# Graph layer with edge messages, normalised nodes and four diffusion hops

A Trainium2 kernel in raw Bass, and a series of changes to it. Each change is traced through the code, then its result is given.

The kernel first sorts edge codes and derives row numbers, then runs an edge phase of 49 steps that gathers node rows, forms gated messages and scatter-adds them into `agg`. A node phase of 66 chunks combines `x` with `agg`, normalises each row and stores it in `x1`. Four hops then gather rows, form running sums on the vector engine, scale them into `us` store them in `u[h]` (hops 0 to 2) and add them into the `total` tables (hops 1 to 3). An output phase adds the last table to twice `x1`, normalises again and writes `out`. Within a Block the engines are ordered only by counted semaphores over tiles with one to four slots.

## The inputs

The reference program's inputs, by name, type and shape:

~~~text
x: float32 [50000, 128]
src: int32 [25000]
dst: int32 [25000]
edge_attr3_4x1: float32 [25000, 4, 1]
edge_attr_70: float32 [25000, 70]
L0_gnn_Wf: float32 [449, 128]
L0_gnn_bf: float32 [128]
L0_gnn_Wq: float32 [128, 128]
L0_gnn_Wk: float32 [128, 128]
L0_gnn_Wa: float32 [128, 1]
L0_gnn_Wu: float32 [128, 128]
L0_gnn_bu: float32 [128]
~~~

## The kernel

This version passes the check below. Parts that the changes do not touch are left out, as marked.

~~~python
from contextlib import ExitStack
import concourse.bass as bass
from concourse import mybir
F32 = mybir.dt.float32
F16 = mybir.dt.float16
I32 = mybir.dt.int32
ALU = mybir.AluOpType
ACT = mybir.ActivationFunctionType
N = 50000
E = 25000
D = 128
H = 4
HF = D // H
EF = 65
Q = 4
ST = Q * 128
NS = -(-E // ST)
NT = NS * Q
NP = NT * 128
HALF = NT // 2
TAIL = E - (NT - 1) * 128
ZP, ZR = 96, 11
ROWS = NS * ZP * ZR
assert ROWS >= N + ST
AW = D + 4
XW = D + 1
EPS = 1e-5
C = 392
M = 128 * C
XROW = M
ZROW = M + 128
UR = ZROW + 8
B = 8
NB = C // B
SN = 512
SHIFT = 15
BIAS = 256
EP, EC = 125, 200
PAD_CODE = (N + BIAS) << SHIFT
PAD = 2.0 ** ((PAD_CODE >> 23) - 127) * (1 + (PAD_CODE & 0x7FFFFF) / 2.0 ** 23)
HI = 98
HG = 4
NHG = 2 * EC // HG
R = 6
NCH = (N // 128) // R
NMAIN = NCH * R * 128
NREST = N - NMAIN
FLIPS = {k: 2 if k == 9 else 1 for k in range(1, 17)}
def sort_before(k):
    return 1 + sum(FLIPS[i] + 2 * i + (2 if i >= 10 else 0) for i in range(1, k))
def build(nc, x, src, dst, e_in, ea_in, Wf, bf, Wq, Wk, Wa, Wu, bu, out):
    key_rows = nc.dram_tensor("key_rows", (NP,), I32).ap()
    agg = nc.dram_tensor("agg", (ROWS, AW), F32).ap()
    x1 = nc.dram_tensor("x1", (N, XW), F32).ap()
    edge_d = nc.dram_tensor("edge_d", (E, 8), F32).ap()
    sorted_d = nc.dram_tensor("sorted_d", (128 * SN,), F32).ap()
    row_of = nc.dram_tensor("row_of", (HI * 512,), I32).ap()
    u = [nc.dram_tensor(f"u{i}", (UR, D), F32).ap() for i in range(3)]
    total = [nc.dram_tensor(f"total{i}", (UR, D), F32).ap() for i in range(3)]
    with ExitStack() as ctx:
        def sb(name, shape, dt=F32, stage=None):
            return (stage or ctx).enter_context(nc.sbuf_tensor(name, shape, dt))
        def sem(name):
            return ctx.enter_context(nc.semaphore(name))
        bank = [ctx.enter_context(nc.psum_tensor(f"bank{i}", [128, 512], F32)) for i in range(8)]
        ident = sb("ident", [128, 128])
        pos = sb("pos", [128, ST])
        part = sb("part", [128, Q])
        after = sb("after", [128, 128])
        ones = sb("ones", [128, ST])
        first_row = sb("first_row", [128, 128])
        eps_t = sb("eps_t", [128, 1])
        key = sb("key", [128, 2 * NT])
        node_idx = sb("node_idx", [128, 2 * NT], I32)
        spare = sb("spare", [128, Q])
        before = sb("before", [128, Q, ST])
        attr = [sb(f"attr{i}", [128, Q, EF + 1]) for i in range(3)]
        za = [sb(f"za{i}", [128, Q, AW]) for i in range(2)]
        junk = sb("junk", [128, Q, ST])
        keyf = sb("keyf", [128, C])
        edge_id = sb("edge_id", [128, C], I32)
        cont = sb("cont", [128, C])
        in_first = sb("in_first", [128, C])
        is_end = sb("is_end", [128, C])
        first_idx = sb("first_idx", [128, 1], I32)
        chain = sb("chain", [128, 128])
        far_i = sb("far_i", [128, C], I32)
        far_row = sb("far_row", [128, C], I32)
        wt = sb("wt", [128, C, H])
        inv = sb("inv", [128, C, H])
        inv_first = sb("inv_first", [128, H])
        cross_sum = sb("cross_sum", [128, D])
# ... lines 93 to 144 left out
        dec_set, key0_done = sem("dec_set"), sem("key0_done")
        def sorted_rows(at):
            return sorted_d[at:at + M].rearrange("(p c) -> p c", c=C)
        with nc.Block() as block:
            @block.gpsimd
            def _(g):
                g.iota(id_i[:, :, :], [[0, 2], [1, EC]], base=0, channel_multiplier=EC).then_inc(iota_done, 1)
                g.iota(pos_i[:, :], [[1, ST]], base=0, channel_multiplier=0).then_inc(iota_done, 1)
                g.iota(part_i[:, :], [[128, Q]], base=0, channel_multiplier=1).then_inc(iota_done, 1)
                for d in range(2):
                    g.iota(rows_i[:, d, 1, :], [[1, 128]], base=N + (Q - 1) * 128,
                           channel_multiplier=0).then_inc(pads_set, 1)
            @block.sync
            def _(sp):
# ... lines 159 to 192 left out
                sp.dma_start(sorted_d[0:128 * SN].rearrange("(p c) -> p c", c=SN), srt[0][:, :]
                             ).then_inc(srt_out, 16)
                sp.wait_ge(srt_out, 16)
                sp.dma_start(code[:, :], sorted_rows(0).bitcast(I32)).then_inc(code_in, 16)
                sp.wait_ge(row_set, 1)
                sp.dma_start(row_of.rearrange("(p c) -> p c", c=512), row_i[:, :]).then_inc(row_out, 16)
                with nc.allow_non_contiguous_dma(reason="one word a row"):
                    sp.dma_start(x1[0:97 * 512, D:XW].rearrange("(p c) o -> p (c o)", c=512),
                                 row_i[0:97, :].bitcast(F32)).then_inc(row_out, 16)
                    sp.dma_start(x1[97 * 512:N, D:XW].rearrange("(p c) o -> p (c o)", p=1),
                                 row_i[97:98, 0:N - 97 * 512].bitcast(F32)).then_inc(row_out, 16)
                sp.wait_ge(row_out, 16 * 3)
                sp.dma_start(fin_idx[:, :], row_of[0:NMAIN].rearrange("(p k) -> p k", p=128)).then_inc(row_out, 16)
                sp.dma_start(fin_rest[:, :], row_of[NMAIN:N].rearrange("(p o) -> p o", o=1)).then_inc(row_out, 16)
                sp.wait_ge(row_out, 16 * 5)
                sp.wait_ge(edge_out, 16)
                sp.wait_ge(key_rows_out, 32)
                sp.wait_ge(code_in, 16)
            @block.scalar
            def _(act):
                act.wait_ge(zero_set, 1)
                for s in range(NS):
                    act.dma_start(agg[s * ZP * ZR:(s + 1) * ZP * ZR, :].rearrange("(p r) w -> p (r w)", p=ZP),
                                  zero[:, :]).then_inc(agg_zeroed, 16)
                for t in (*u, total[2]):
                    act.dma_start(t[ZROW:UR, :], zero[0:UR - ZROW, 0:D]).then_inc(agg_zeroed, 16)
                act.wait_ge(agg_zeroed, (NS + 4) * 16)
            @block.tensor
            def _(pe):
                pe.wait_ge(rows_f_set, 1)
                pe.wait_ge(const_set, 2)
                for i in range(4):
                    t = pe.transpose(bank[0][:, i * HALF:(i + 1) * HALF], rows_f[:, i, :], ident[0:HALF, 0:HALF])
                t.then_inc(key_t_done, 1)
                pe.wait_ge(w_in, 176)
                pe.transpose(bank[1][:, 0:128], wqk[:, 0, :], ident[:, :])
                pe.transpose(bank[1][:, 128:256], wqk[:, 1, :], ident[:, :]).then_inc(w_t, 1)
                pe.wait_ge(w_tc, 2)
                pe.matmul(bank[2][:, 0:128], wqk_t[:, 0, :], wqk_t[:, 1, :], start=True, stop=True).then_inc(w_m, 1)
                def turn(of, to, n):
                    pe.wait_ge(srt_set, n)
                    for i in range(4):
                        c = slice(i * 128, (i + 1) * 128)
                        t = pe.transpose(to[:, c], of[:, c], ident[:, :])
                    t.then_inc(srt_turned, 1)
                for k in range(10, 17):
                    a = sum(i + (2 if i >= 10 else 0) for i in range(1, k)) % 2
                    turn(srt[a], bank[3], sort_before(k) + FLIPS[k])
                    turn(srt[(a + 1 + k - 9) % 2], bank[4], sort_before(k) + FLIPS[k] + 1 + 2 * (k - 9))
                for n in range(NHG):
                    pe.wait_ge(hot_set, n + 1)
                    for i in range(HG):
                        t = pe.matmul(bank[5][0:HI, :], hot_hi[n % 2][:, i, :], hot_lo[n % 2][:, i, :],
                                      start=(n == 0 and i == 0), stop=(n == NHG - 1 and i == HG - 1))
                    t.then_inc(counted, 1)
                pe.wait_ge(cnt_set, 2)
                pe.matmul(bank[6][0:HI, 0:1], after[0:HI, 0:HI], row_sum[:, :], start=True, stop=True
                          ).then_inc(base_done, 1)
                pe.wait_ge(dec_set, 3)
                pe.transpose(bank[7][:, 0:128], key0[:, :], ident[:, :]).then_inc(key0_done, 1)
            @block.vector
            def _(v):
# ... lines 255 to 302 left out
                v.wait_ge(key_t_done, 1)
                v.tensor_copy(key[:, :], bank[0][:, 0:2 * NT]).then_inc(key_set, 1)
                v.wait_ge(w_in, 176)
                v.tensor_tensor(w_src[:, 0, :], w_raw[:, 0, :], w_raw[:, 2, :], ALU.add).then_inc(w_set, 1)
# ... lines 307 to 317 left out
                def compare(a, s, n):
                    v.wait_ge(srt_set, n)
                    lo, hi = (srt[a][:, :].rearrange("p (g t s) -> p g t s", t=2, s=s)[:, :, i, :] for i in range(2))
                    lo_out, hi_out = (srt[1 - a][:, :].rearrange("p (g t s) -> p g t s", t=2, s=s)[:, :, i, :]
                                      for i in range(2))
                    v.tensor_tensor(lo_out, lo, hi, ALU.min).then_inc(srt_set, 1)
                    v.tensor_tensor(hi_out, lo, hi, ALU.max).then_inc(srt_set, 1)
# ... lines 325 to 410 left out
                v.wait_ge(cnt_set, 19)
                v.tensor_tensor(row_i[:, :], span_f[:, 0, :], span_r[:, 1, :], ALU.add).then_inc(row_set, 1)
                v.wait_ge(code_in, 16)
                v.tensor_scalar(edge_id[:, :], code[:, :], (1 << SHIFT) - 1, None, ALU.bitwise_and).then_inc(dec_set, 1)
# ... lines 415 to 464 left out
        with nc.Block() as block:
            @block.sync
            def _(sp):
                for s in range(NS):
                    t, par = s % 3, s % 2
                    if s >= 3:
                        sp.wait_ge(turned, s - 2)
                        sp.wait_ge(mask_set, s - 2)
                    if s == NS - 1:
                        sp.dma_start(attr[t][:, 0:Q - 1, 0:EF],
                                     ea_in[s * ST:s * ST + (Q - 1) * 128, 0:EF]
                                     .rearrange("(j p) f -> p j f", p=128)).then_inc(attr_in[t], 16)
                        sp.dma_start(attr[t][:, Q - 1, 0:EF], ea_in[0:128, 0:EF]).then_inc(attr_in[t], 16)
                        sp.wait_ge(attr_in[t], s // 3 * 16 + 32)
                        sp.dma_start(attr[t][0:TAIL, Q - 1, 0:EF], ea_in[E - TAIL:E, 0:EF]).then_inc(attr_in[t], 16)
                    else:
                        sp.dma_start(attr[t][:, :, 0:EF], ea_in[s * ST:(s + 1) * ST, 0:EF]
                                     .rearrange("(j p) f -> p j f", p=128)).then_inc(attr_in[t], 16)
                    if s >= 2:
                        sp.wait_ge(same_set, s - 1)
                        sp.wait_ge(n_earlier, s - 1)
                    sp.dma_start(key_row[par][:, :], key_rows[s * ST:(s + 1) * ST]
                                 .rearrange("(o n) -> o n", o=1).to_broadcast([128, ST])).then_inc(row_in[par], 16)
            @block.gpsimd
            def _(g):
                def scatter(s):
                    g.wait_ge(sc_done, s + 1)
                    g.wait_ge(r_copied, s + 1)
                    if s >= 1:
                        g.wait_ge(scat[(s - 1) % 2], ((s - 1) // 2 + 1) * 64)
                    for j in range(Q):
                        g.indirect_dma_start(agg[:, :], bass.IndirectOffsetOnAxis(
                            ap=sc_idx[:, s * Q + j:s * Q + j + 1], axis=0),
                            summed[s % 2][:, j, :], None, compute_op=ALU.add).then_inc(scat[s % 2], 16)
                for s in range(NS):
                    if s >= 3:
                        g.wait_ge(turned, s - 2)
                    for j in range(Q):
                        g.indirect_dma_start(xs[s % 3][:, j, :], None, x[:, :], bass.IndirectOffsetOnAxis(
                            ap=node_idx[:, s * Q + j:s * Q + j + 1], axis=0)).then_inc(x_in[s % 3], 16)
                    for j in range(Q):
                        c = NT + s * Q + j
                        g.indirect_dma_start(xd[s % 3][:, j, :], None, x[:, :], bass.IndirectOffsetOnAxis(
                            ap=node_idx[:, c:c + 1], axis=0)).then_inc(x_in[s % 3], 16)
                    if s >= 2:
                        scatter(s - 2)
                for s in (NS - 2, NS - 1):
                    scatter(s)
                for i in range(2):
                    g.wait_ge(scat[i], (NS + 1 - i) // 2 * 64)
            @block.tensor
            def _(pe):
# ... lines 517 to 527 left out
                for s in range(NS):
                    i = s % 3
                    pe.wait_ge(x_in[i], (s // 3 + 1) * 128)
                    pe.wait_ge(attr_in[i], s // 3 * 16 + (48 if s == NS - 1 else 16))
                    for j in range(Q):
                        c = slice(j * 128, (j + 1) * 128)
# ... lines 534 to 551 left out
            def _(act):
                def copy_sums(s):
                    act.wait_ge(r_done, s + 1)
                    if s >= 2:
                        act.wait_ge(scat[s % 2], s // 2 * 64)
                    act.copy(summed[s % 2][:, 0:2, :], r_bank[0][:, 0:2 * AW].rearrange("p (j w) -> p j w", j=2)
                             ).then_inc(half_copied, 1)
                    act.wait_ge(half_copied, s + 1)
                    act.copy(summed[s % 2][:, 2:4, :], r_bank[1][:, 0:2 * AW].rearrange("p (j w) -> p j w", j=2)
                             ).then_inc(r_copied, 1)
                for s in range(NS):
                    act.wait_ge(turned, s + 1)
                    if s >= 1:
                        act.wait_ge(mm_done, s)
                    act.copy(xs_t[:, :], t_src[:, :]).then_inc(turned_sb, 1)
                    act.copy(xd_t[:, :], t_dst[:, :]).then_inc(turned_sb, 1)
                    act.copy(attr_t[:, :], t_attr[0:EF + 1, :]).then_inc(turned_sb, 1)
                    act.wait_ge(neg_set, s + 1)
                    act.activation(ex[:, :], neg[:, :], ACT.Exp).then_inc(ex_set, 1)
                    if s >= 1:
                        copy_sums(s - 1)
                    act.wait_ge(logit_set, s * Q + Q)
                    act.activation(att[:, :], logit[:, :], ACT.Tanh).then_inc(att_set, 1)
                    act.wait_ge(att_set, s + 1)
                    act.activation(exp_att[:, :], att[:, :], ACT.Exp).then_inc(exp_set, 1)
                copy_sums(NS - 1)
            @block.vector
            def _(v):
                for s in range(NS):
                    i, par = s % 3, s % 2
                    tile = slice(s * Q, (s + 1) * Q)
                    v.wait_ge(attr_in[i], s // 3 * 16 + (48 if s == NS - 1 else 16))
                    v.tensor_scalar(mask[:, :], attr[i][:, :, 0], 8.0, None, ALU.is_lt).then_inc(mask_set, 1)
                    v.wait_ge(row_in[par], s // 2 * 16 + 16)
                    if s >= 2:
                        v.wait_ge(r_done, s - 1)
                    for a in range(Q):
                        t = v.tensor_scalar(same[par][:, a, :], key_row[par][:, :], key[:, s * Q + a:s * Q + a + 1],
                                            None, ALU.is_equal)
                    t.then_inc(same_set, 1)
                    v.wait_ge(mm_done, s + 1)
                    v.tensor_scalar(neg[:, :], b_h[:, :], 0.0, None, ALU.min).then_inc(neg_set, 1)
                    for a in range(Q):
                        c = (a + 1) * 128
                        t = v.scalar_tensor_tensor(junk[:, a, 0:c], key_row[par][:, 0:c], key[:, s * Q + a:s * Q + a + 1],
                                                   before[:, a, 0:c], ALU.is_equal, ALU.mult,
                                                   accum_out=earlier[:, s * Q + a:s * Q + a + 1])
                    t.then_inc(n_earlier, 1)
                    v.wait_ge(ex_set, s + 1)
                    v.scalar_tensor_tensor(act_f[:, :], b_h[:, :], 0.0, ex[:, :], ALU.max, ALU.add
                                           ).then_inc(act_set, 1)
                    v.wait_ge(act_set, s * (Q + 1) + 1)
                    v.wait_ge(mask_set, s + 1)
                    for j in range(Q):
                        c = slice(j * 128, (j + 1) * 128)
                        v.tensor_scalar(act_f[:, c], act_f[:, c], -1.0, mask[:, j:j + 1], ALU.add, ALU.mult
                                        ).then_inc(act_set, 1)
# ... lines 609 to 619 left out
                    v.wait_ge(sc_set, s * 2 + 2)
                    v.tensor_tensor(sc_idx[:, tile], sc_tmp[:, tile], key[:, tile], ALU.add).then_inc(sc_done, 1)
                    v.wait_ge(exp_set, s + 1)
                    v.tensor_copy(za[par][:, :, D], att[:, :]).then_inc(att_put, 1)
                    v.wait_ge(att_put, s + 1)
                    v.tensor_tensor(za[par][:, :, 0:D], act_f[:, :].rearrange("p (j f) -> p j f", j=Q),
# ... lines 626 to 633 left out
        e_carry = sb("e_carry", [128, H], F32, held)
        xc = [sb(f"xc{i}", [128, R * XW], F32, held) for i in range(4)]
        ag = [sb(f"ag{i}", [128, R, AW], F32, held) for i in range(4)]
        decay = sb("decay", [128, 4, R], F32, held)
        xa = sb("xa", [128, R, D], F32, held)
        xa_t = sb("xa_t", [128, R * 128], F32, held)
        res = [sb(f"res{i}", [128, R, D], F32, held) for i in range(4)]
        normed = [sb(f"normed{i}", [128, R, D], F32, held) for i in range(2)]
        stats = sb("stats", [128, R, 6], F32, held)
        mv = [sb(f"mv{i}", [128, R, 2], F32, held) for i in range(4)]
        log_v = [sb(f"log_v{i}", [128, R], F32, held) for i in range(2)]
        rstd = [sb(f"rstd{i}", [128, R], F32, held) for i in range(4)]
        shift = [sb(f"shift{i}", [128, R], F32, held) for i in range(4)]
        def shape(s):
            return (NREST, 1) if s == NCH else (128, R)
        def chunk(a, s, w):
            if s == NCH:
                return a[NMAIN:N, 0:w].rearrange("(p r) f -> p r f", r=1)
            v = a[0:NMAIN, 0:w].rearrange("(p c r) f -> p c r f", p=128, r=R)[:, s, :, :]
            return v
        def norm_sems(tag):
            return (*(sem(tag + n) for n in ("res_set", "stat_set", "mv_set", "log_set", "rstd_set", "shift_set",
                                             "normed_set")), [sem(f"{tag}written{i}") for i in range(2)])
        def moments(v, s, sems):
            P, RR = shape(s)
            res_set, stat_set, mv_set, log_set, rstd_set, shift_set, normed_set, written = sems
            v.wait_ge(res_set, s + 1)
            for r in range(RR):
                t = v.bn_stats(stats[0:P, r, :], res[s % 4][0:P, r, :])
            t.then_inc(stat_set, 1)
            v.wait_ge(stat_set, s + 1)
            for r in range(RR):
                t = v.bn_aggr(mv[s % 4][0:P, r, :], stats[0:P, r, :])
            t.then_inc(mv_set, 1)
        def root(act, s, sems):
            P, RR = shape(s)
            res_set, stat_set, mv_set, log_set, rstd_set, shift_set, normed_set, written = sems
            act.wait_ge(mv_set, s + 1)
            act.activation(log_v[s % 2][0:P, 0:RR], mv[s % 4][0:P, 0:RR, 1], ACT.Ln, bias=eps_t[0:P, 0:1]
                           ).then_inc(log_set, 1)
            act.wait_ge(log_set, s + 1)
            act.activation(rstd[s % 4][0:P, 0:RR], log_v[s % 2][0:P, 0:RR], ACT.Exp, scale=-0.5).then_inc(rstd_set, 1)
        def shifts(v, s, sems):
            P, RR = shape(s)
            res_set, stat_set, mv_set, log_set, rstd_set, shift_set, normed_set, written = sems
            v.wait_ge(rstd_set, s + 1)
            v.scalar_tensor_tensor(shift[s % 4][0:P, 0:RR], mv[s % 4][0:P, 0:RR, 0], -1.0, rstd[s % 4][0:P, 0:RR],
                                   ALU.mult, ALU.mult).then_inc(shift_set, 1)
        def scale(act, s, sems):
            P, RR = shape(s)
            res_set, stat_set, mv_set, log_set, rstd_set, shift_set, normed_set, written = sems
            act.wait_ge(shift_set, s + 1)
            if s >= 2:
                act.wait_ge(written[s % 2], s // 2 * 16)
            for r in range(RR):
                t = act.activation(normed[s % 2][0:P, r, :], res[s % 4][0:P, r, :], ACT.Identity,
                                   bias=shift[s % 4][0:P, r:r + 1], scale=rstd[s % 4][0:P, r:r + 1])
            t.then_inc(normed_set, 1)
        def put(sp, s, sems, to):
            P, RR = shape(s)
            res_set, stat_set, mv_set, log_set, rstd_set, shift_set, normed_set, written = sems
            sp.wait_ge(normed_set, s + 1)
            sp.dma_start(chunk(to, s, D), normed[s % 2][0:P, 0:RR, :]).then_inc(written[s % 2], 16)
        def xcv(slot, P, RR, w):
            return xc[slot][0:P, 0:RR * w].rearrange("p (r f) -> p r f", r=RR)
        chunk_in = [sem(f"n_chunk_in{i}") for i in range(4)]
        xa_t_set, decay_set, xa_set, xa_turned, node_mm = (sem("n_" + n) for n in (
            "xa_t_set", "decay_set", "xa_set", "xa_turned", "node_mm"))
        edge_in = sem("n_edge_in")
        wt_set, last_done = sem("n_wt_set"), sem("n_last_done")
        n_sems = norm_sems("n_")
        n_res, n_normed, n_written = n_sems[0], n_sems[6], n_sems[7]
        def halves(s):
            return 1 if s == NCH else 2
        with nc.Block() as block:
            @block.sync
            def _(sp):
                for s in range(NCH + 1):
                    P, RR = shape(s)
                    if s >= 4:
                        sp.wait_ge(n_res, s - 3)
                    sp.dma_start(xcv(s % 4, P, RR, D), chunk(x, s, D)).then_inc(chunk_in[s % 4], 16)
                    sp.dma_start(ag[s % 4][0:P, 0:RR, :], chunk(agg, s, AW)).then_inc(chunk_in[s % 4], 16)
                    if s >= 4:
                        put(sp, s - 4, n_sems, x1)
                for s in range(NCH - 3, NCH + 1):
                    put(sp, s, n_sems, x1)
                for i in range(2):
                    sp.wait_ge(n_written[i], (NCH + 2 - i) // 2 * 16)
            @block.gpsimd
            def _(g):
                for c in range(C):
                    g.indirect_dma_start(edge_s[:, c, :], None, edge_d[:, :], bass.IndirectOffsetOnAxis(
                        ap=edge_id[:, c:c + 1], axis=0)).then_inc(edge_in, 16)
                g.wait_ge(edge_in, C * 16)
            @block.scalar
            def _(act):
                act.preload_act_table_set("natural_log_exp_and_others")
                for s in range(NCH + 4):
                    if s <= NCH:
                        P, RR = shape(s)
                        act.wait_ge(chunk_in[s % 4], s // 4 * 32 + 32)
                        act.activation(decay[0:P, s % 4, 0:RR], ag[s % 4][0:P, 0:RR, D], ACT.Exp, scale=-1.0
                                       ).then_inc(decay_set, 1)
                    if 2 <= s <= NCH + 2:
                        root(act, s - 2, n_sems)
                    if s >= 3:
                        scale(act, s - 3, n_sems)
                    if s <= NCH:
                        act.wait_ge(xa_turned, s + 1)
                        if s >= 1:
                            act.wait_ge(node_mm, s)
                        b = 4 * (s % 2)
                        for h in range(halves(s)):
                            c = min(RR - 4 * h, 4) * 128
                            act.copy(xa_t[:, h * 512:h * 512 + c], bank[b + h][:, 0:c]).then_inc(xa_t_set, 1)
            @block.tensor
            def _(pe):
                for s in range(NCH + 1):
                    P, RR = shape(s)
                    b = 4 * (s % 2)
                    pe.wait_ge(xa_set, s + 1)
                    for r in range(RR):
                        t = pe.transpose(bank[b + r // 4][:, r % 4 * 128:r % 4 * 128 + P], xa[0:P, r, :],
                                         ident[0:P, 0:P])
                    t.then_inc(xa_turned, 1)
                    if s >= 2:
                        pe.wait_ge(n_res, s - 1)
                    for h in range(halves(s)):
                        c = min(RR - 4 * h, 4)
                        pe.matmul(bank[b + 2 + h][0:P, 0:c * 128], first_row[:, 0:P],
                                  bu4[:, 0:c, :].rearrange("p r f -> p (r f)"), start=True, stop=False)
                    pe.wait_ge(xa_t_set, s * 2 + halves(s))
                    for r in range(RR):
                        o = bank[b + 2 + r // 4][0:P, r % 4 * 128:r % 4 * 128 + 128]
                        t = pe.matmul(o, xa_t[:, r * 128:r * 128 + P], wu[:, :], start=False,
                                      stop=(r % 4 == 3 or r == RR - 1))
                    t.then_inc(node_mm, 1)
                pe.wait_ge(wt_set, 10)
                pe.matmul(bank[0][:, 0:H], chain[:, :], e_last[:, :], start=True, stop=True).then_inc(last_done, 1)
            @block.vector
            def _(v):
                def make_xa(s):
                    P, RR = shape(s)
# ... lines 778 to 785 left out
                def make_res(s):
                    P, RR = shape(s)
# ... lines 788 to 825 left out
                v.wait_ge(wt_set, 17)
                v.scalar_tensor_tensor(inv[:, :, :].rearrange("p c h -> p h c"), e_sum[:, :, :], 0.0, e_sum[:, :, :],
                                       ALU.is_equal, ALU.add).then_inc(wt_set, 1)
                v.wait_ge(wt_set, 18)
                v.reciprocal(inv[:, :, :], inv[:, :, :]).then_inc(wt_set, 1)
                v.wait_ge(wt_set, 19)
                for h in range(H):
                    v.tensor_tensor_reduce(junk[:, h, 0:C], inv[:, :, h], is_end[:, :], 1.0, 0.0, ALU.mult, ALU.add,
                                           inv_first[:, h:h + 1]).then_inc(wt_set, 1)
                v.wait_ge(wt_set, 23)
        held.close()
        gx = [sb(f"gx{i}", [128, B * XW], F32, held) for i in range(4)]
        zt = [sb(f"zt{i}", [128, B, D], F32, held) for i in range(2)]
        us = [sb(f"us{i}", [128, B, D], F32, held) for i in range(3)]
        tp = [sb(f"tp{i}", [128, B, D], F32, held) for i in range(3)]
        tn = [sb(f"tn{i}", [128, B, D], F32, held) for i in range(3)]
        first_u = sb("first_u", [128, D], F32, held)
        cross = sb("cross", [128, D], F32, held)
        g_in = [sem(f"h_g_in{i}") for i in range(4)]
        t_in = [sem(f"h_t_in{i}") for i in range(3)]
        u_out = [sem(f"h_u_out{i}") for i in range(3)]
        t_out = [sem(f"h_t_out{i}") for i in range(3)]
        (z_set, run_set, us_set, tn_set, row_kept, first_in, carried, x_set, x_out) = (sem("h_" + n) for n in (
            "z_set", "run_set", "us_set", "tn_set", "row_kept", "first_in", "carried", "x_set", "x_out"))
        def hop(h):
# ... lines 851 to 854 left out
            so_far = (None, u[0], total[0], total[1])[h]
            target = total[h - 1] if h else None
            done = h * NB
            run0, x0 = h * C, h * 3
            t0 = (h - 1) * NB
            def slot(b, m, n):
                return n * ((NB - 1 - b % m) // m + 1) + b // m
            def rows(t, b):
                return t[0:M, :].rearrange("(p c) f -> p c f", c=C)[:, b * B:(b + 1) * B, :]
            def outs(i, n):
                return slot(i, 3, n + 1) * 16
            def gxv(i):
                return gx[i][:, 0:B * width].rearrange("p (j f) -> p j f", j=B)
            with nc.Block() as block:
                @block.sync
                def _(sp):
                    for b in range(NB + 1):
                        if h and b < NB:
                            if b >= 3:
                                sp.wait_ge(tn_set, t0 + b - 2)
                            sp.dma_start(tp[b % 3][:, :, :], rows(so_far, b)).then_inc(t_in[b % 3], 16)
                        if b >= 1:
                            k = b - 1
                            if h:
                                sp.wait_ge(tn_set, t0 + k + 1)
                                sp.dma_start(rows(target, k), tn[k % 3][:, :, :]).then_inc(t_out[k % 3], 16)
                    sp.wait_ge(x_set, x0 + 3)
                    if h < 3:
                        sp.dma_start(u[h][XROW:XROW + 128, :], cross[:, :]).then_inc(x_out, 16)
                        for i in range(3):
                            sp.wait_ge(u_out[i], outs(i, h))
                    else:
                        sp.dma_start(target[XROW:XROW + 128, :], cross[:, :]).then_inc(x_out, 16)
                    if h:
                        for i in range(3):
                            sp.wait_ge(t_out[i], outs(i, h - 1))
                    sp.wait_ge(x_out, h * 16 + 16)
                @block.gpsimd
                def _(g):
                    for b in range(NB):
                        if b >= 4:
                            g.wait_ge(z_set, done + b - 3)
                            if h == 0:
                                g.wait_ge(row_kept, b - 3)
                        for j in range(B):
                            c = b * B + j
                            g.indirect_dma_start(gx[b % 4][:, j * width:(j + 1) * width], None, source[:, :],
                                                 bass.IndirectOffsetOnAxis(ap=idx[:, c:c + 1], axis=0)
                                                 ).then_inc(g_in[b % 4], 16)
                    for i in range(3):
                        if h < 3:
                            g.wait_ge(u_out[i], outs(i, h))
                        else:
                            g.wait_ge(t_out[i], outs(i, 2))
                    table = u[h] if h < 3 else target
                    g.indirect_dma_start(first_u[:, :], None, table[0:M, :],
                                         bass.IndirectOffsetOnAxis(ap=first_idx[:, 0:1], axis=0)
                                         ).then_inc(first_in, 16)
                    g.wait_ge(first_in, h * 16 + 16)
                @block.tensor
                def _(pe):
                    pe.wait_ge(run_set, run0 + C - 1)
                    pe.matmul(bank[0][:, 0:D], chain[:, :], zt[(NB - 1) % 2][:, B - 1, :], start=True, stop=True
                              ).then_inc(carried, 1)
                @block.scalar
                def _(act):
                    for b in range(NB):
                        if h == 0:
                            act.wait_ge(g_in[b % 4], (slot(b, 4, h) + 1) * B * 16)
                            act.copy(far_row[:, b * B:(b + 1) * B], gxv(b % 4)[:, :, D].bitcast(I32)
                                     ).then_inc(row_kept, 1)
                        if h < 3:
                            act.wait_ge(us_set, done + b + 1)
                            act.dma_start(rows(u[h], b), us[b % 3][:, :, :]).then_inc(u_out[b % 3], 16)
                @block.vector
                def _(v):
                    for b in range(NB):
                        cs = slice(b * B, (b + 1) * B)
                        z = zt[b % 2]
                        v.wait_ge(g_in[b % 4], (slot(b, 4, h) + 1) * B * 16)
                        v.tensor_tensor(z[:, :, :].rearrange("p j (h f) -> p j h f", h=H),
                                        gxv(b % 4)[:, :, 0:D].rearrange("p j (h f) -> p j h f", h=H),
                                        wt[:, cs, :].unsqueeze(3).to_broadcast([128, B, H, HF]), ALU.mult
                                        ).then_inc(z_set, 1)
                        v.wait_ge(z_set, done + b + 1)
                        for j in range(B):
                            c = b * B + j
                            if c == 0:
                                continue
                            prev = z[:, j - 1, :] if j else zt[1 - b % 2][:, B - 1, :]
                            if c >= 2:
                                v.wait_ge(run_set, run0 + c - 1)
                            v.scalar_tensor_tensor(z[:, j, :], prev, cont[:, c:c + 1], z[:, j, :], ALU.mult, ALU.add
                                                   ).then_inc(run_set, 1)
                        v.wait_ge(run_set, run0 + b * B + B - 1)
                        if h < 3 and b >= 3:
                            v.wait_ge(u_out[b % 3], slot(b, 3, h) * 16)
                        v.tensor_tensor(us[b % 3][:, :, :].rearrange("p j (h f) -> p j h f", h=H),
                                        z[:, :, :].rearrange("p j (h f) -> p j h f", h=H),
                                        inv[:, cs, :].unsqueeze(3).to_broadcast([128, B, H, HF]), ALU.mult
                                        ).then_inc(us_set, 1)
                        if h:
                            v.wait_ge(t_in[b % 3], slot(b, 3, h - 1) * 16 + 16)
                            if b >= 3:
                                v.wait_ge(t_out[b % 3], slot(b, 3, h - 1) * 16)
                            v.wait_ge(us_set, done + b + 1)
                            v.scalar_tensor_tensor(tn[b % 3][:, :, :], us[b % 3][:, :, :], share, tp[b % 3][:, :, :],
                                                   ALU.mult, ALU.add).then_inc(tn_set, 1)
                    v.wait_ge(carried, h + 1)
                    v.tensor_tensor(cross[:, :].rearrange("p (h f) -> p h f", h=H),
                                    bank[0][:, 0:D].rearrange("p (h f) -> p h f", h=H),
                                    inv_first[:, :].unsqueeze(2).to_broadcast([128, H, HF]), ALU.mult
                                    ).then_inc(x_set, 1)
                    v.wait_ge(x_set, x0 + 1)
                    v.scalar_tensor_tensor(cross_sum[:, :], cross[:, :], share, cross_sum[:, :], ALU.mult, ALU.add
                                           ).then_inc(run_set, 1)
                    v.wait_ge(first_in, h * 16 + 16)
                    v.wait_ge(run_set, run0 + C)
                    if h < 3:
                        v.tensor_tensor(cross[:, :], cross[:, :], first_u[:, :], ALU.add).then_inc(x_set, 2)
                    else:
                        v.tensor_tensor(cross[:, :], cross_sum[:, :], first_u[:, :], ALU.add).then_inc(x_set, 2)
        for h in range(4):
            hop(h)
        held.close()
        xc = [sb(f"o_xc{i}", [128, R * XW], F32, held) for i in range(4)]
        ag = [sb(f"o_ag{i}", [128, R, AW], F32, held) for i in range(4)]
        res = [sb(f"o_res{i}", [128, R, D], F32, held) for i in range(4)]
        normed = [sb(f"o_normed{i}", [128, R, D], F32, held) for i in range(2)]
        stats = sb("o_stats", [128, R, 6], F32, held)
        mv = [sb(f"o_mv{i}", [128, R, 2], F32, held) for i in range(4)]
        log_v = [sb(f"o_log_v{i}", [128, R], F32, held) for i in range(2)]
        rstd = [sb(f"o_rstd{i}", [128, R], F32, held) for i in range(4)]
        shift = [sb(f"o_shift{i}", [128, R], F32, held) for i in range(4)]
        o_in = [sem(f"o_in{i}") for i in range(4)]
        o_row = [sem(f"o_row{i}") for i in range(4)]
        o_sems = norm_sems("o_")
        o_res, o_normed, o_written = o_sems[0], o_sems[6], o_sems[7]
        with nc.Block() as block:
            @block.sync
            def _(sp):
                for s in range(NCH + 1):
                    P, RR = shape(s)
                    if s >= 4:
                        sp.wait_ge(o_res, s - 3)
                    sp.dma_start(xcv(s % 4, P, RR, XW), chunk(x1, s, XW)).then_inc(o_in[s % 4], 16)
                    if s >= 4:
                        put(sp, s - 4, o_sems, out)
                for s in range(NCH - 3, NCH + 1):
                    put(sp, s, o_sems, out)
                for i in range(2):
                    sp.wait_ge(o_written[i], (NCH + 2 - i) // 2 * 16)
            @block.gpsimd
            def _(g):
                for s in range(NCH + 1):
                    P, RR = shape(s)
                    if s >= 4:
                        g.wait_ge(o_res, s - 3)
                    for r in range(RR):
                        at = fin_rest[:, :] if s == NCH else fin_idx[:, s * R + r:s * R + r + 1]
                        g.indirect_dma_start(ag[s % 4][0:P, r, 0:D], None, total[2][:, :],
                                             bass.IndirectOffsetOnAxis(ap=at, axis=0)).then_inc(o_row[s % 4], 16)
            @block.scalar
            def _(act):
                for s in range(NCH + 2):
                    if s <= NCH:
                        root(act, s, o_sems)
                    if s >= 1:
                        scale(act, s - 1, o_sems)
            @block.vector
            def _(v):
                for s in range(NCH + 2):
                    if s <= NCH:
                        P, RR = shape(s)
                        v.wait_ge(o_in[s % 4], s // 4 * 16 + 16)
                        v.wait_ge(o_row[s % 4], (s // 4 * R + RR) * 16)
                        if s >= 4:
                            v.wait_ge(o_normed, s - 3)
                        v.scalar_tensor_tensor(res[s % 4][0:P, 0:RR, :], xcv(s % 4, P, RR, XW)[:, :, 0:D], 2.0,
                                               ag[s % 4][0:P, 0:RR, 0:D], ALU.mult, ALU.add).then_inc(o_res, 1)
                        moments(v, s, o_sems)
                    if s >= 1:
                        shifts(v, s - 1, o_sems)
_INS = ['x', 'src', 'dst', 'edge_attr3_4x1', 'edge_attr_70', 'L0_gnn_Wf', 'L0_gnn_bf', 'L0_gnn_Wq', 'L0_gnn_Wk',
        'L0_gnn_Wa', 'L0_gnn_Wu', 'L0_gnn_bu']
def kernel(**inputs):
# ... lines 1041 to 1046 left out
    for name in _INS:
        a = _np.ascontiguousarray(inputs[name])
        arrays[f"in_{name}_dram"] = a
        args.append(nc.dram_tensor(f"in_{name}_dram", a.shape, _mybir.dt.from_np(a.dtype), kind="ExternalInput").ap())
    args.append(nc.dram_tensor("out_0_dram", (N, D), _mybir.dt.float32, kind="ExternalOutput").ap())
# ... lines 1052 to 1055 left out
~~~

## The check

Each version is built for the chip and then run in the instruction-level simulator with its race detector on. The run must end, and the outputs must be finite and agree with the reference within bounds. A version can fail by a data race (a PSUM bank conflict among them), a semaphore race, a deadlock, NaN or inf, wrong values, a read of memory that it has not written, or a refusal by the build. The simulator fills memory that was never written with NaN and refuses most reads of bytes that still belong to an earlier tile.

## Change 1, to the kernel above

~~~diff
--- before.py
+++ after.py
@@ -641,7 +641,7 @@
         normed = [sb(f"normed{i}", [128, R, D], F32, held) for i in range(2)]
         stats = sb("stats", [128, R, 6], F32, held)
         mv = [sb(f"mv{i}", [128, R, 2], F32, held) for i in range(4)]
-        log_v = [sb(f"log_v{i}", [128, R], F32, held) for i in range(2)]
+        log_v = sb("log_v", [128, R], F32, held)
         rstd = [sb(f"rstd{i}", [128, R], F32, held) for i in range(4)]
         shift = [sb(f"shift{i}", [128, R], F32, held) for i in range(4)]
         def shape(s):
@@ -669,10 +669,10 @@
             P, RR = shape(s)
             res_set, stat_set, mv_set, log_set, rstd_set, shift_set, normed_set, written = sems
             act.wait_ge(mv_set, s + 1)
-            act.activation(log_v[s % 2][0:P, 0:RR], mv[s % 4][0:P, 0:RR, 1], ACT.Ln, bias=eps_t[0:P, 0:1]
+            act.activation(log_v[0:P, 0:RR], mv[s % 4][0:P, 0:RR, 1], ACT.Ln, bias=eps_t[0:P, 0:1]
                            ).then_inc(log_set, 1)
             act.wait_ge(log_set, s + 1)
-            act.activation(rstd[s % 4][0:P, 0:RR], log_v[s % 2][0:P, 0:RR], ACT.Exp, scale=-0.5).then_inc(rstd_set, 1)
+            act.activation(rstd[s % 4][0:P, 0:RR], log_v[0:P, 0:RR], ACT.Exp, scale=-0.5).then_inc(rstd_set, 1)
         def shifts(v, s, sems):
             P, RR = shape(s)
             res_set, stat_set, mv_set, log_set, rstd_set, shift_set, normed_set, written = sems
@@ -875,6 +875,9 @@
                             sp.dma_start(tp[b % 3][:, :, :], rows(so_far, b)).then_inc(t_in[b % 3], 16)
                         if b >= 1:
                             k = b - 1
+                            if h < 3:
+                                sp.wait_ge(us_set, done + k + 1)
+                                sp.dma_start(rows(u[h], k), us[k % 3][:, :, :]).then_inc(u_out[k % 3], 16)
                             if h:
                                 sp.wait_ge(tn_set, t0 + k + 1)
                                 sp.dma_start(rows(target, k), tn[k % 3][:, :, :]).then_inc(t_out[k % 3], 16)
@@ -918,14 +921,11 @@
                               ).then_inc(carried, 1)
                 @block.scalar
                 def _(act):
-                    for b in range(NB):
-                        if h == 0:
+                    if h == 0:
+                        for b in range(NB):
                             act.wait_ge(g_in[b % 4], (slot(b, 4, h) + 1) * B * 16)
                             act.copy(far_row[:, b * B:(b + 1) * B], gxv(b % 4)[:, :, D].bitcast(I32)
                                      ).then_inc(row_kept, 1)
-                        if h < 3:
-                            act.wait_ge(us_set, done + b + 1)
-                            act.dma_start(rows(u[h], b), us[b % 3][:, :, :]).then_inc(u_out[b % 3], 16)
                 @block.vector
                 def _(v):
                     for b in range(NB):
@@ -983,7 +983,7 @@
         normed = [sb(f"o_normed{i}", [128, R, D], F32, held) for i in range(2)]
         stats = sb("o_stats", [128, R, 6], F32, held)
         mv = [sb(f"o_mv{i}", [128, R, 2], F32, held) for i in range(4)]
-        log_v = [sb(f"o_log_v{i}", [128, R], F32, held) for i in range(2)]
+        log_v = sb("o_log_v", [128, R], F32, held)
         rstd = [sb(f"o_rstd{i}", [128, R], F32, held) for i in range(4)]
         shift = [sb(f"o_shift{i}", [128, R], F32, held) for i in range(4)]
         o_in = [sem(f"o_in{i}") for i in range(4)]
~~~

The change keeps one `log_v` tile instead of two in each normalisation phase, and moves the stores of `us` into `u[h]` from the scalar queue to the sync queue. Two things are to be checked: whether each `ACT.Exp` in `root` has read `log_v` before the next `ACT.Ln` overwrites it, and whether `us_set`, `tn_set` and `u_out` let `sp` and the vector engine advance without a circular wait.

In the output phase the scalar loop calls `root(act, s, o_sems)` before `scale(act, s - 1, o_sems)`. At s = 0 `scale` is skipped, so behind chunk 0's `ACT.Exp`, which reads `o_log_v`, comes chunk 1's `ACT.Ln`, which writes the same tile. Its only wait is `act.wait_ge(mv_set, s + 1)`, value 2. The vector engine raises that count in `moments(v, s, o_sems)` for chunk 1, and only afterwards calls `shifts(v, s - 1, o_sems)`, which waits on `rstd_set`. A count of 2 therefore says nothing about chunk 0's `ACT.Exp`. Queue position does not either: the Trainium skill's page "ScalarE: Activation LUTs" has back-to-back ACTIVATEs overlapping.

In a hop, `sp` stores block k in iteration k + 1, after `us_set` reaches `done + k + 1`. The vector engine's block b awaits the store of block b - 3 and the `tp` load of block b. Up to those, `sp` awaits `us_set` and `tn_set` only through block b - 2, so no circle closes.

The overwrite of `o_log_v` stays unordered against its reader.

Verdict: it fails with a data race.

Result: the version failed with a data race.

~~~text
RaceCondition: Single-core race (core 0)
WRITE(o_log_v) without proper synchronization with prior op READ(o_log_v) which is Activation instruction #1216, but this WRITE is only synchronized with Activation instructions through #1215.
Prior Instruction I-27723 : ACT Activation wait:S[o_log_set]>=1 out=[dt.float32@o_rstd0_set:[[6, 128], [1, 6]]] in=[dt.float32@o_log_v_set:[[6, 128], [1, 6]], 0, -0.5, 0] func=ActivationFunctionType.Exp  update:S[o_rstd_set]++1
Current Instruction I-27725 : ACT Activation wait:S[o_mv_set]>=2 out=[dt.float32@o_log_v_set:[[6, 128], [1, 6]]] in=[dt.float32@o_mv1_set+1:[[12, 128], [2, 6]], dt.float32@eps_t_set:[[1, 128], [1, 1]], 1, 0] func=ActivationFunctionType.Ln  update:S[o_log_set]++1
~~~

## Change 2, to the kernel above

~~~diff
--- before.py
+++ after.py
@@ -76,7 +76,7 @@
         before = sb("before", [128, Q, ST])
         attr = [sb(f"attr{i}", [128, Q, EF + 1]) for i in range(3)]
         za = [sb(f"za{i}", [128, Q, AW]) for i in range(2)]
-        junk = sb("junk", [128, Q, ST])
+        junk = sb("junk", [128, ST])
         keyf = sb("keyf", [128, C])
         edge_id = sb("edge_id", [128, C], I32)
         cont = sb("cont", [128, C])
@@ -593,7 +593,7 @@
                     v.tensor_scalar(neg[:, :], b_h[:, :], 0.0, None, ALU.min).then_inc(neg_set, 1)
                     for a in range(Q):
                         c = (a + 1) * 128
-                        t = v.scalar_tensor_tensor(junk[:, a, 0:c], key_row[par][:, 0:c], key[:, s * Q + a:s * Q + a + 1],
+                        t = v.scalar_tensor_tensor(junk[:, 0:c], key_row[par][:, 0:c], key[:, s * Q + a:s * Q + a + 1],
                                                    before[:, a, 0:c], ALU.is_equal, ALU.mult,
                                                    accum_out=earlier[:, s * Q + a:s * Q + a + 1])
                     t.then_inc(n_earlier, 1)
@@ -641,7 +641,7 @@
         normed = [sb(f"normed{i}", [128, R, D], F32, held) for i in range(2)]
         stats = sb("stats", [128, R, 6], F32, held)
         mv = [sb(f"mv{i}", [128, R, 2], F32, held) for i in range(4)]
-        log_v = [sb(f"log_v{i}", [128, R], F32, held) for i in range(2)]
+        log_v = sb("log_v", [128, R], F32, held)
         rstd = [sb(f"rstd{i}", [128, R], F32, held) for i in range(4)]
         shift = [sb(f"shift{i}", [128, R], F32, held) for i in range(4)]
         def shape(s):
@@ -669,10 +669,10 @@
             P, RR = shape(s)
             res_set, stat_set, mv_set, log_set, rstd_set, shift_set, normed_set, written = sems
             act.wait_ge(mv_set, s + 1)
-            act.activation(log_v[s % 2][0:P, 0:RR], mv[s % 4][0:P, 0:RR, 1], ACT.Ln, bias=eps_t[0:P, 0:1]
+            act.activation(log_v[0:P, 0:RR], mv[s % 4][0:P, 0:RR, 1], ACT.Ln, bias=eps_t[0:P, 0:1]
                            ).then_inc(log_set, 1)
             act.wait_ge(log_set, s + 1)
-            act.activation(rstd[s % 4][0:P, 0:RR], log_v[s % 2][0:P, 0:RR], ACT.Exp, scale=-0.5).then_inc(rstd_set, 1)
+            act.activation(rstd[s % 4][0:P, 0:RR], log_v[0:P, 0:RR], ACT.Exp, scale=-0.5).then_inc(rstd_set, 1)
         def shifts(v, s, sems):
             P, RR = shape(s)
             res_set, stat_set, mv_set, log_set, rstd_set, shift_set, normed_set, written = sems
@@ -830,7 +830,7 @@
                 v.reciprocal(inv[:, :, :], inv[:, :, :]).then_inc(wt_set, 1)
                 v.wait_ge(wt_set, 19)
                 for h in range(H):
-                    v.tensor_tensor_reduce(junk[:, h, 0:C], inv[:, :, h], is_end[:, :], 1.0, 0.0, ALU.mult, ALU.add,
+                    v.tensor_tensor_reduce(junk[:, 0:C], inv[:, :, h], is_end[:, :], 1.0, 0.0, ALU.mult, ALU.add,
                                            inv_first[:, h:h + 1]).then_inc(wt_set, 1)
                 v.wait_ge(wt_set, 23)
         held.close()
@@ -875,6 +875,9 @@
                             sp.dma_start(tp[b % 3][:, :, :], rows(so_far, b)).then_inc(t_in[b % 3], 16)
                         if b >= 1:
                             k = b - 1
+                            if h < 3:
+                                sp.wait_ge(us_set, done + k + 1)
+                                sp.dma_start(rows(u[h], k), us[k % 3][:, :, :]).then_inc(u_out[k % 3], 16)
                             if h:
                                 sp.wait_ge(tn_set, t0 + k + 1)
                                 sp.dma_start(rows(target, k), tn[k % 3][:, :, :]).then_inc(t_out[k % 3], 16)
@@ -907,7 +910,7 @@
                         else:
                             g.wait_ge(t_out[i], outs(i, 2))
                     table = u[h] if h < 3 else target
-                    g.indirect_dma_start(first_u[:, :], None, table[0:M, :],
+                    g.indirect_dma_start(first_u[:, :], None, table[:, :],
                                          bass.IndirectOffsetOnAxis(ap=first_idx[:, 0:1], axis=0)
                                          ).then_inc(first_in, 16)
                     g.wait_ge(first_in, h * 16 + 16)
@@ -918,14 +921,11 @@
                               ).then_inc(carried, 1)
                 @block.scalar
                 def _(act):
-                    for b in range(NB):
-                        if h == 0:
+                    if h == 0:
+                        for b in range(NB):
                             act.wait_ge(g_in[b % 4], (slot(b, 4, h) + 1) * B * 16)
                             act.copy(far_row[:, b * B:(b + 1) * B], gxv(b % 4)[:, :, D].bitcast(I32)
                                      ).then_inc(row_kept, 1)
-                        if h < 3:
-                            act.wait_ge(us_set, done + b + 1)
-                            act.dma_start(rows(u[h], b), us[b % 3][:, :, :]).then_inc(u_out[b % 3], 16)
                 @block.vector
                 def _(v):
                     for b in range(NB):
@@ -983,7 +983,7 @@
         normed = [sb(f"o_normed{i}", [128, R, D], F32, held) for i in range(2)]
         stats = sb("o_stats", [128, R, 6], F32, held)
         mv = [sb(f"o_mv{i}", [128, R, 2], F32, held) for i in range(4)]
-        log_v = [sb(f"o_log_v{i}", [128, R], F32, held) for i in range(2)]
+        log_v = sb("o_log_v", [128, R], F32, held)
         rstd = [sb(f"o_rstd{i}", [128, R], F32, held) for i in range(4)]
         shift = [sb(f"o_shift{i}", [128, R], F32, held) for i in range(4)]
         o_in = [sem(f"o_in{i}") for i in range(4)]
~~~

The change shrinks `junk` to one row shared by all its writers, keeps a single `log_v`, issues the `u[h]` stores from sync, and gathers `first_u` from all of `table`. Two things are to be checked: whether successive writes to the shared `junk` are ordered and nothing needs their contents, and whether the gather over `table[:, :]` uses only written rows and is ordered against the `cross` store.

`junk` is now [128, 512], and the edge loop's four `scalar_tensor_tensor` calls write it from column 0: 128 columns for a = 0, then 256, 384 and 512. Only the fourth carries `t.then_inc(n_earlier, 1)`, and no `wait_ge` stands between them. At s = 0 the write for a = 1 covers columns 0 to 127 with nothing showing that the write for a = 0 has completed. No printed line reads `junk`, and the sums go to separate columns of `earlier`, so a chip would lose nothing; the detector still sees two unordered writes.

The gather keeps `first_idx`, whose values already addressed a table of M rows, all stored once the `u_out` or `t_out` waits pass. The `cross` store waits for `x_set` at `x0 + 3`, raised only after `first_in`. That place holds.

Two more faults exist. The four `tensor_tensor_reduce` calls share `junk[:, 0:C]` with no wait between them, and chunk 1's `ACT.Ln` overwrites `o_log_v` without waiting for chunk 0's `ACT.Exp`. Both stand in later Blocks, so the edge loop is met first.

Verdict: it fails with a data race.

Result: the version failed with a data race.

~~~text
RaceCondition: Single-core race (core 0)
WRITE(junk) without proper synchronization with prior op WRITE(junk) which is DVE instruction #1194, but this WRITE is only synchronized with DVE instructions through #1187.
Prior Instruction I-7793 : DVE TensorScalarPtr out=[dt.float32@junk_set:[[512, 128], [1, 128]], dt.float32@earlier_set:[[196, 128], [1, 1]]] in=[dt.int32@key_row0_set:[[512, 128], [1, 128]], dt.float32@key_set:[[392, 128], [1, 1]], dt.float32@before_set:[[2048, 128], [1, 128]]] op0=AluOpType.is_equal reverse0=False op1=AluOpType.mult reverse1=False apply_transpose=False is_tensor_scalar_addr=False is_scalar_tensor_tensor=True is_tensor_tensor_scan=False negate_second_output=False 
[cut]
~~~

## Change 3, to the kernel above

~~~diff
--- before.py
+++ after.py
@@ -875,6 +875,9 @@
                             sp.dma_start(tp[b % 3][:, :, :], rows(so_far, b)).then_inc(t_in[b % 3], 16)
                         if b >= 1:
                             k = b - 1
+                            if h < 3:
+                                sp.wait_ge(us_set, done + k + 1)
+                                sp.dma_start(rows(u[h], k), us[k % 3][:, :, :]).then_inc(u_out[k % 3], 16)
                             if h:
                                 sp.wait_ge(tn_set, t0 + k + 1)
                                 sp.dma_start(rows(target, k), tn[k % 3][:, :, :]).then_inc(t_out[k % 3], 16)
@@ -907,7 +910,7 @@
                         else:
                             g.wait_ge(t_out[i], outs(i, 2))
                     table = u[h] if h < 3 else target
-                    g.indirect_dma_start(first_u[:, :], None, table[0:M, :],
+                    g.indirect_dma_start(first_u[:, :], None, table[:, :],
                                          bass.IndirectOffsetOnAxis(ap=first_idx[:, 0:1], axis=0)
                                          ).then_inc(first_in, 16)
                     g.wait_ge(first_in, h * 16 + 16)
@@ -918,14 +921,11 @@
                               ).then_inc(carried, 1)
                 @block.scalar
                 def _(act):
-                    for b in range(NB):
-                        if h == 0:
+                    if h == 0:
+                        for b in range(NB):
                             act.wait_ge(g_in[b % 4], (slot(b, 4, h) + 1) * B * 16)
                             act.copy(far_row[:, b * B:(b + 1) * B], gxv(b % 4)[:, :, D].bitcast(I32)
                                      ).then_inc(row_kept, 1)
-                        if h < 3:
-                            act.wait_ge(us_set, done + b + 1)
-                            act.dma_start(rows(u[h], b), us[b % 3][:, :, :]).then_inc(u_out[b % 3], 16)
                 @block.vector
                 def _(v):
                     for b in range(NB):
~~~

The change issues the stores of `us` into `u[h]` from the sync queue instead of the scalar queue, and gathers `first_u` from `table[:, :]` instead of `table[0:M, :]`. Two things are to be checked: whether the waits on `us_set`, `tn_set` and `u_out` order those stores without a circular wait, and whether the gather takes only written rows and is ordered against the `cross` store at `XROW`.

`sp` stores block k in its iteration k + 1, after `sp.wait_ge(us_set, done + k + 1)`. Before writing `us` in block b, the vector engine awaits `u_out[b % 3]` at `slot(b, 3, h) * 16`, the store of block b - 3, issued in iteration b - 2. It also needs the `tp` load of block b, ahead of which `sp` awaits `us_set` and `tn_set` only through block b - 2. What block b needs from `sp` rests on earlier blocks alone, so no circle closes. The three semaphores see 17, 16 and 16 stores a hop, the counts in `slot`, with one store in flight on each.

`first_idx` is untouched, and the base and row pitch of `table` are the same under either slice. Its values addressed M = 50176 rows in the passing kernel, and 49 blocks of 8 columns over 128 partitions store all of those. `g` awaits all of them through `u_out`, or `t_out` in hop 3. The `cross` store at `XROW` needs `x_set` at `x0 + 3`; the last two increments follow `v.wait_ge(first_in, h * 16 + 16)`, so the gather has landed by then.

Verdict: it passes the check.

Result: the version passed the check.

## Change 4, to the kernel above

This one passes the check and is taken as given; a later change starts from it.

~~~diff
--- before.py
+++ after.py
@@ -679,17 +679,21 @@
             v.wait_ge(rstd_set, s + 1)
             v.scalar_tensor_tensor(shift[s % 4][0:P, 0:RR], mv[s % 4][0:P, 0:RR, 0], -1.0, rstd[s % 4][0:P, 0:RR],
                                    ALU.mult, ALU.mult).then_inc(shift_set, 1)
-        def scale(act, s, sems):
+        def scale(act, s, sems, rows=None):
             P, RR = shape(s)
             res_set, stat_set, mv_set, log_set, rstd_set, shift_set, normed_set, written = sems
             act.wait_ge(shift_set, s + 1)
             if s >= 2:
                 act.wait_ge(written[s % 2], s // 2 * 16)
             for r in range(RR):
-                t = act.activation(normed[s % 2][0:P, r, :], res[s % 4][0:P, r, :], ACT.Identity,
+                t = act.activation(normed[s % 2][0:P, r, 0:D], res[s % 4][0:P, r, :], ACT.Identity,
                                    bias=shift[s % 4][0:P, r:r + 1], scale=rstd[s % 4][0:P, r:r + 1])
-            t.then_inc(normed_set, 1)
-        def put(sp, s, sems, to):
+            if rows is None:
+                t.then_inc(normed_set, 1)
+            else:
+                at = fin_rest[:, :] if s == NCH else rows[:, s * R:s * R + R]
+                act.copy(normed[s % 2][0:P, 0:RR, D].bitcast(I32), at).then_inc(normed_set, 1)
+        def put(sp, s, sems, to, w=D):
             P, RR = shape(s)
             res_set, stat_set, mv_set, log_set, rstd_set, shift_set, normed_set, written = sems
             sp.wait_ge(normed_set, s + 1)
~~~

## Change 5, on top of change 4

~~~diff
--- before.py
+++ after.py
@@ -196,15 +196,10 @@
                 sp.dma_start(code[:, :], sorted_rows(0).bitcast(I32)).then_inc(code_in, 16)
                 sp.wait_ge(row_set, 1)
                 sp.dma_start(row_of.rearrange("(p c) -> p c", c=512), row_i[:, :]).then_inc(row_out, 16)
-                with nc.allow_non_contiguous_dma(reason="one word a row"):
-                    sp.dma_start(x1[0:97 * 512, D:XW].rearrange("(p c) o -> p (c o)", c=512),
-                                 row_i[0:97, :].bitcast(F32)).then_inc(row_out, 16)
-                    sp.dma_start(x1[97 * 512:N, D:XW].rearrange("(p c) o -> p (c o)", p=1),
-                                 row_i[97:98, 0:N - 97 * 512].bitcast(F32)).then_inc(row_out, 16)
-                sp.wait_ge(row_out, 16 * 3)
+                sp.wait_ge(row_out, 16)
                 sp.dma_start(fin_idx[:, :], row_of[0:NMAIN].rearrange("(p k) -> p k", p=128)).then_inc(row_out, 16)
                 sp.dma_start(fin_rest[:, :], row_of[NMAIN:N].rearrange("(p o) -> p o", o=1)).then_inc(row_out, 16)
-                sp.wait_ge(row_out, 16 * 5)
+                sp.wait_ge(row_out, 16 * 3)
                 sp.wait_ge(edge_out, 16)
                 sp.wait_ge(key_rows_out, 32)
                 sp.wait_ge(code_in, 16)
@@ -638,7 +633,7 @@
         xa = sb("xa", [128, R, D], F32, held)
         xa_t = sb("xa_t", [128, R * 128], F32, held)
         res = [sb(f"res{i}", [128, R, D], F32, held) for i in range(4)]
-        normed = [sb(f"normed{i}", [128, R, D], F32, held) for i in range(2)]
+        normed = [sb(f"normed{i}", [128, R, XW], F32, held) for i in range(2)]
         stats = sb("stats", [128, R, 6], F32, held)
         mv = [sb(f"mv{i}", [128, R, 2], F32, held) for i in range(4)]
         log_v = [sb(f"log_v{i}", [128, R], F32, held) for i in range(2)]
@@ -697,7 +692,7 @@
             P, RR = shape(s)
             res_set, stat_set, mv_set, log_set, rstd_set, shift_set, normed_set, written = sems
             sp.wait_ge(normed_set, s + 1)
-            sp.dma_start(chunk(to, s, D), normed[s % 2][0:P, 0:RR, :]).then_inc(written[s % 2], 16)
+            sp.dma_start(chunk(to, s, w), normed[s % 2][0:P, 0:RR, 0:w]).then_inc(written[s % 2], 16)
         def xcv(slot, P, RR, w):
             return xc[slot][0:P, 0:RR * w].rearrange("p (r f) -> p r f", r=RR)
         chunk_in = [sem(f"n_chunk_in{i}") for i in range(4)]
@@ -719,9 +714,9 @@
                     sp.dma_start(xcv(s % 4, P, RR, D), chunk(x, s, D)).then_inc(chunk_in[s % 4], 16)
                     sp.dma_start(ag[s % 4][0:P, 0:RR, :], chunk(agg, s, AW)).then_inc(chunk_in[s % 4], 16)
                     if s >= 4:
-                        put(sp, s - 4, n_sems, x1)
+                        put(sp, s - 4, n_sems, x1, XW)
                 for s in range(NCH - 3, NCH + 1):
-                    put(sp, s, n_sems, x1)
+                    put(sp, s, n_sems, x1, XW)
                 for i in range(2):
                     sp.wait_ge(n_written[i], (NCH + 2 - i) // 2 * 16)
             @block.gpsimd
@@ -742,7 +737,7 @@
                     if 2 <= s <= NCH + 2:
                         root(act, s - 2, n_sems)
                     if s >= 3:
-                        scale(act, s - 3, n_sems)
+                        scale(act, s - 3, n_sems, fin_idx)
                     if s <= NCH:
                         act.wait_ge(xa_turned, s + 1)
                         if s >= 1:
@@ -867,6 +862,10 @@
                 return t[0:M, :].rearrange("(p c) f -> p c f", c=C)[:, b * B:(b + 1) * B, :]
             def outs(i, n):
                 return slot(i, 3, n + 1) * 16
+            def by_head(t):
+                return t[:, :, :].rearrange("p j (h f) -> p (j h) f", h=H)
+            def per_head(w, cs):
+                return w[:, cs, :].rearrange("p j h -> p (j h)").unsqueeze(2).to_broadcast([128, B * H, HF])
             def gxv(i):
                 return gx[i][:, 0:B * width].rearrange("p (j f) -> p j f", j=B)
             with nc.Block() as block:
@@ -879,6 +878,9 @@
                             sp.dma_start(tp[b % 3][:, :, :], rows(so_far, b)).then_inc(t_in[b % 3], 16)
                         if b >= 1:
                             k = b - 1
+                            if h < 3:
+                                sp.wait_ge(us_set, done + k + 1)
+                                sp.dma_start(rows(u[h], k), us[k % 3][:, :, :]).then_inc(u_out[k % 3], 16)
                             if h:
                                 sp.wait_ge(tn_set, t0 + k + 1)
                                 sp.dma_start(rows(target, k), tn[k % 3][:, :, :]).then_inc(t_out[k % 3], 16)
@@ -922,14 +924,11 @@
                               ).then_inc(carried, 1)
                 @block.scalar
                 def _(act):
-                    for b in range(NB):
-                        if h == 0:
+                    if h == 0:
+                        for b in range(NB):
                             act.wait_ge(g_in[b % 4], (slot(b, 4, h) + 1) * B * 16)
                             act.copy(far_row[:, b * B:(b + 1) * B], gxv(b % 4)[:, :, D].bitcast(I32)
                                      ).then_inc(row_kept, 1)
-                        if h < 3:
-                            act.wait_ge(us_set, done + b + 1)
-                            act.dma_start(rows(u[h], b), us[b % 3][:, :, :]).then_inc(u_out[b % 3], 16)
                 @block.vector
                 def _(v):
                     for b in range(NB):
~~~

The change fills column `D` of `x1` through `normed` and `put` rather than by separate stores from `row_i`, moves the `u[h]` stores to sync, and defines two view helpers. Two things are to be checked: whether each `x1` row receives its own node's number, bits intact, before hop 0 gathers it, and whether `us_set`, `tn_set` and `u_out` order the moved stores without a circular wait.

`fin_idx` holds `row_of[p * 390 + k]` in partition p, and `scale` copies columns `s * R:s * R + R`. `chunk` gives partition p the rows p * 390 + s * 6 + r, so number and row agree; the last 80 rows pair with `fin_rest` one to one. Three transfers now raise `row_out`, matching the wait for `16 * 3`. The copy is integer to integer, and the Trainium skill's page "ScalarE: Activation LUTs" gives FP32 internally. The numbers index `total[2]`, with 50312 rows, far below 2^24, so they survive exactly. `normed_set` rises when the copy completes, behind the activations in a strict FIFO queue, as it rose on the last of the activations in the passing kernel. `put` stores 129 columns, and `sp` awaits 33 stores on each `n_written` before the node Block ends, ahead of hop 0.

In the hops, `sp` stores block k after `us_set` reaches `done + k + 1`. The vector engine's block b awaits the store of block b - 3 and the `tp` load of block b, ahead of which `sp` awaits `us_set` and `tn_set` only through block b - 2. No circle closes, and 17, 16 and 16 stores match `outs`.

Verdict: it passes the check.

Result: the version passed the check.

## Change 6, on top of change 5

~~~diff
--- before.py
+++ after.py
@@ -714,9 +714,9 @@
                     sp.dma_start(xcv(s % 4, P, RR, D), chunk(x, s, D)).then_inc(chunk_in[s % 4], 16)
                     sp.dma_start(ag[s % 4][0:P, 0:RR, :], chunk(agg, s, AW)).then_inc(chunk_in[s % 4], 16)
                     if s >= 4:
-                        put(sp, s - 4, n_sems, x1, XW)
+                        put(sp, s - 4, n_sems, x1)
                 for s in range(NCH - 3, NCH + 1):
-                    put(sp, s, n_sems, x1, XW)
+                    put(sp, s, n_sems, x1)
                 for i in range(2):
                     sp.wait_ge(n_written[i], (NCH + 2 - i) // 2 * 16)
             @block.gpsimd
@@ -737,7 +737,7 @@
                     if 2 <= s <= NCH + 2:
                         root(act, s - 2, n_sems)
                     if s >= 3:
-                        scale(act, s - 3, n_sems, fin_idx)
+                        scale(act, s - 3, n_sems)
                     if s <= NCH:
                         act.wait_ge(xa_turned, s + 1)
                         if s >= 1:
@@ -935,10 +935,16 @@
                         cs = slice(b * B, (b + 1) * B)
                         z = zt[b % 2]
                         v.wait_ge(g_in[b % 4], (slot(b, 4, h) + 1) * B * 16)
-                        v.tensor_tensor(z[:, :, :].rearrange("p j (h f) -> p j h f", h=H),
-                                        gxv(b % 4)[:, :, 0:D].rearrange("p j (h f) -> p j h f", h=H),
-                                        wt[:, cs, :].unsqueeze(3).to_broadcast([128, B, H, HF]), ALU.mult
-                                        ).then_inc(z_set, 1)
+                        if h == 0:
+                            for i in range(H):
+                                f = slice(i * HF, (i + 1) * HF)
+                                t = v.scalar_tensor_tensor(z[:, :, f], gxv(b % 4)[:, :, f], 1.0,
+                                                           wt[:, cs, i].unsqueeze(2).to_broadcast([128, B, HF]),
+                                                           ALU.mult, ALU.mult)
+                            t.then_inc(z_set, 1)
+                        else:
+                            v.scalar_tensor_tensor(by_head(z), by_head(gxv(b % 4)), 1.0, per_head(wt, cs),
+                                                   ALU.mult, ALU.mult).then_inc(z_set, 1)
                         v.wait_ge(z_set, done + b + 1)
                         for j in range(B):
                             c = b * B + j
@@ -952,10 +958,8 @@
                         v.wait_ge(run_set, run0 + b * B + B - 1)
                         if h < 3 and b >= 3:
                             v.wait_ge(u_out[b % 3], slot(b, 3, h) * 16)
-                        v.tensor_tensor(us[b % 3][:, :, :].rearrange("p j (h f) -> p j h f", h=H),
-                                        z[:, :, :].rearrange("p j (h f) -> p j h f", h=H),
-                                        inv[:, cs, :].unsqueeze(3).to_broadcast([128, B, H, HF]), ALU.mult
-                                        ).then_inc(us_set, 1)
+                        v.scalar_tensor_tensor(by_head(us[b % 3]), by_head(z), 1.0, per_head(inv, cs),
+                                               ALU.mult, ALU.mult).then_inc(us_set, 1)
                         if h:
                             v.wait_ge(t_in[b % 3], slot(b, 3, h - 1) * 16 + 16)
                             if b >= 3:
~~~

The change drops the `XW` and `fin_idx` arguments from the node phase's `put` and `scale` calls, and computes `zt` and `us` by `scalar_tensor_tensor` on per-head views. Two things are to be checked: whether `by_head` and `per_head` pair each head with its own weight and `z_set` covers all of `z`, and whether column `D` of `x1` is written before hop 0 copies it into `far_row`.

`by_head` merges block column and head into 8 * 4 = 32 groups of 32 features, and `per_head` merges the weights in the same order, j * 4 + h, so each group meets its own weight. Hop 0 instead takes the slices 0:32 to 96:128, each with `wt[:, cs, i]`; the four writes cover all 128 columns. `z_set` rises once a block, on the last of them in a strict FIFO queue, so the counts from `done` still fit. That place holds.

`put` now takes its default `w=D` and `scale` its default `rows=None`. The copy into column D of `normed` is not issued, and the store covers `x1` columns 0 to 127. In the version it starts from, the sync queue no longer stores `row_i` into `x1`; `put` with `XW` was the only printed writer of column 128. `x1` is an internal DRAM tensor, so that word keeps the simulator's NaN in every row.

Hop 0 gathers `width` columns a row, and `act.copy(far_row[:, b * B:(b + 1) * B], gxv(b % 4)[:, :, D].bitcast(I32)` needs column D among them. The first gather moves 128 rows, each with one unwritten word.

Verdict: it produces NaN or inf.

Result: the version produced NaN or inf.

~~~text
NonfiniteError: x1 has 128 nan elements, 0.7751937984496124% of the runs that the gather moves
~~~
